# A change to a kernel

A Trainium2 kernel in raw Bass. Each change is traced through the code before it is run; then its result is given, and at the end why.

## The inputs

From the reference program:

~~~python
kernel_name = 'mk_conv_preact_d2_conv_nhwc384_r2_4deea0'
~~~

The reference program's inputs, by name, type and shape:

~~~text
x: float32 [16, 56, 56, 192]
L0_conv_W_attn: float32 [192, 54]
L0_conv_b_attn: float32 [54]
L0_conv_W_v: float32 [192, 192]
L0_conv_b_v: float32 [192]
L0_conv_W_proj: float32 [192, 192]
L0_conv_b_proj: float32 [192]
L1_conv_qkv_weight: float32 [576, 192]
L1_conv_qkv_bias: float32 [576]
L1_conv_proj_weight: float32 [192, 192]
L1_conv_proj_bias: float32 [192]
L1_conv_rel_pos_bias_table: float32 [169, 12]
~~~

## The kernel

This version passes the check below. Parts that the changes do not touch are left out, as marked.

~~~python
from contextlib import ExitStack
import numpy as np
import concourse.bass as bass
from concourse import mybir
F32 = mybir.dt.float32
BF16 = mybir.dt.bfloat16
ALU = mybir.AluOpType
ACT = mybir.ActivationFunctionType
AX = mybir.AxisListType
B, H, W, C = 16, 56, 56, 192
HALF = C // 2
EPS = 1e-5
GROUP = C // 32
OHEADS, KK = 6, 9
LOGITS = OHEADS * KK
LP = 66
HK = LOGITS // 2
SPLITS = 3
ROWS = 8
CHUNKS = H // ROWS
CT = ROWS * W
TT = 112
NT = CT // TT
REPS = 2 * KK
PROJECT_SLOTS = (7, 8, 9, 11, 12, 14)
RING = 6
PADD = 6
WS, SHIFT = 7, 3
NH, HD = 12, 16
NW = W // WS
N = WS * WS
RT = NW * N
PAIRS = NW // 2
SLOT = 64
HH = NH // 2
NTAB = 2 * WS - 1
XP = W + SHIFT
ONE = 1
QKV = 8
STEP_TILES = ((0, 1, 2), (3, 4, 5), (6, 7), ())
BDMA = HH * 2
def mixer(nc, x, wa, ba, wv, bv, wp, bp, wqkv, bqkv, wo, bo, table, sel_in, gmat_in, mask_in, out):
    ctx = ExitStack()
    with ctx:
        def sb(name, shape, dt=F32):
            return ctx.enter_context(nc.sbuf_tensor(name, shape, dt))
        def sem(name):
            return ctx.enter_context(nc.semaphore(name))
        ident = sb("ident", [128, 128])
        identb = sb("identb", [128, 128], BF16)
        gmat = sb("gmat", [HALF, HALF])
        self32 = sb("self32", [HK * SPLITS, KK * HALF])
        sel = sb("sel", [HK * SPLITS, KK, HALF], BF16)
        wa_s = sb("wa_s", [HALF, 2, LOGITS])
        ba_s = sb("ba_s", [LOGITS, 1])
        wv_s = sb("wv_s", [HALF, 2, C])
        wp_s = sb("wp_s", [HALF, 2, C])
        bias = sb("bias", [HALF, 7, 2])
        bout = sb("bout", [HALF, 2])
# ... lines 60 to 65 left out
        xa = sb("xa", [HALF, 2, XP, XP])
# ... lines 67 to 88 left out
        prod = sb("prod", [HALF, RING, CT])
        ptail = sb("ptail", [HALF, 3, CT])
        psum_p = sb("psum_p", [HALF, CT])
        y0 = sb("y0", [HALF, 2, CT])
# ... lines 93 to 95 left out
        ks = sb("ks", [HALF, 2, RT])
        kbd = sb("kbd", [HALF, 2, 2, HH, RT // 2])
# ... lines 98 to 107 left out
        P = ctx.enter_context(nc.psum_tensor("P", [128, 8, 512], F32))
# ... lines 109 to 125 left out
        rep_mm = sem("rep_mm"); prod_ok = sem("prod_ok"); tail_ok = sem("tail_ok"); padd_ok = sem("padd_ok")
        o_mm = sem("o_mm"); x1_kept = sem("x1_kept"); x1_stat = sem("x1_stat"); x1_wrap = sem("x1_wrap")
        xw_ok = sem("xw_ok"); xr_ok = sem("xr_ok"); qkv_mm = sem("qkv_mm"); qkv_kept = sem("qkv_kept")
        k_in = [sem("k_in0"), sem("k_in1")]; v_in = sem("v_in")
        sc_mm = sem("sc_mm"); t_add = sem("t_add"); t_max = sem("t_max"); t_sub = sem("t_sub")
        p_exp = sem("p_exp"); p_sum = sem("p_sum"); p_rec = sem("p_rec"); p_norm = sem("p_norm")
# ... lines 132 to 134 left out
        counted = [x_turned, g_table, x_kept, x_stat, g_agg, g_mean, g_dev, g_sq, g_var, g_std,
                   g_rstd, g_ready, xn_ok, l_mm, l_kept, l_turned, v_mm, v_kept, s_max,
                   s_sub, s_exp, s_sum, s_rec, s_norm, sp_hi, sp_rest, sp_mid, sp_low,
                   a_turned, a_kept, rep_mm, prod_ok, tail_ok, padd_ok, o_mm, x1_kept, x1_stat,
                   x1_wrap, xw_ok, xr_ok, qkv_mm, qkv_kept, v_in, sc_mm, t_add, t_max,
                   t_sub, p_exp, p_sum, p_rec, p_norm, p_turned, p_kept, y_mm, y_kept,
                   out_mm, res_kept, out_ok, *x_in, *k_in, *out_in]
        block = ctx.enter_context(nc.Block())
        def x_load(sp, i, c, slot):
            src = x[bass.ds(i * (H * W) + c * CT, CT), :].rearrange("(t p) n -> p t n", p=TT)
            return sp.dma_start(xin[:, slot, :, :], src)
        NCONST = 20
        @block.sync
        def _(sp):
            def load_bias(j, v):
                for h in range(2):
                    sp.dma_start(bias[:, j, h:h + 1], v[h * HALF:(h + 1) * HALF].rearrange("(p a) -> p a", a=1)
                                 ).then_inc(consts_in, 16)
            sp.dma_start(wn, wqkv.rearrange("(b p) n -> p b n", p=HALF)).then_inc(consts_in, 16)
            sp.dma_start(wno, wo.rearrange("(b p) n -> p b n", p=HALF)).then_inc(consts_in, 16)
            sp.dma_start(wa_s[:], wa.rearrange("(h p) n -> p h n", p=HALF)).then_inc(consts_in, 16)
            sp.dma_start(wv_s[:], wv.rearrange("(h p) n -> p h n", p=HALF)).then_inc(consts_in, 16)
            sp.dma_start(wp_s[:], wp.rearrange("(h p) n -> p h n", p=HALF)).then_inc(consts_in, 16)
            sp.dma_start(gmat[:], gmat_in).then_inc(consts_in, 16)
            sp.dma_start(self32[:], sel_in).then_inc(consts_in, 16)
# ... lines 160 to 167 left out
            for s in range(2):
                for r in range(WS):
                    p0 = s * SLOT + r * WS
                    src = bass.AP(tensor=table.tensor, offset=table.offset + r * NTAB * NH,
                                  ap=[[NH, WS], [NTAB * NH, WS], [1, WS * NH]])
                    dst = ts_[p0:p0 + WS, 0, :].rearrange("p (a b) -> p a b", a=WS)
# ... lines 174 to 178 left out
            with sp.Fori(0, B) as i:
                after = sp.snap((i + 1) % B)
                sp.wait_ge(x_turned, ONE + 2 * CHUNKS * (i + 1))
                for c in range(2):
                    x_load(sp, after, c, c).then_inc(x_in[c], 16)
                def spread_k(w, d):
                    R = NW * i + w
                    made = sp.to_reg(ONE + QKV * R + 2)
                    used = sp.to_reg(ONE + 2 * PAIRS * R
                                     + (0 if isinstance(w, int) and w == 0 else 4 * d + 4 - 2 * PAIRS))
                    sp.wait_ge(qkv_kept, made)
                    sp.wait_ge(sc_mm, used)
                    for h in range(2):
                        for m in range(HH):
                            sp.dma_start(kbd[HD * m:HD * m + HD, d, h, m, :],
                                         ks[HD * m:HD * m + HD, h, d * (RT // 2):(d + 1) * (RT // 2)]
                                         ).then_inc(k_in[d], 16)
                def spread_v(w, par):
                    R = NW * i + w
                    made = sp.to_reg(ONE + QKV * (R + 1))
                    used = sp.to_reg(ONE + (PAIRS * NW * i if isinstance(w, int) and w < 2 else PAIRS * (R - 1)))
                    sp.wait_ge(qkv_kept, made)
                    sp.wait_ge(y_mm, used)
                    for s in range(2):
                        for e in range(2):
                            sp.dma_start(vbd[N * e:N * e + N, par, s::2, :],
                                         vs[N * s:N * s + N, :, e, :]).then_inc(v_in, 16)
                def store(w, p):
                    R = NW * i + w
                    sp.wait_ge(out_ok, ONE + PAIRS * R + p + 1)
                    row = WS * w + SHIFT + 2 * p
                    if isinstance(w, int):
                        row %= H
                    n = min(TT, RT - TT * p)
                    sp.dma_start(out[bass.ds(i * (H * W) + row * W, n), :], ot[0:n, p, :]
                                 ).then_inc(out_in[p], 16)
                def row_dmas(w, par, first, last, loads):
# ... lines 216 to 249 left out
        def _(pe):
# ... lines 251 to 267 left out
            pe.wait_ge(w_cast, 1)
            def stay_warm(n, bank=7):
                for _ in range(n):
                    mm(P[:, bank, :], identb[:], junk[:], start=True, stop=True)
            def group_norm(g, bank, idle, between=(None, None)):
                stay_warm(idle[0], bank)
                pe.wait_ge(g_agg, ONE + 3 * (g + 1))
                mm(P[0:HALF, 6, 0:2], gmat[:], mv[:, :, 0], start=True, stop=True).then_inc(g_mean, 1)
                if between[0]:
                    between[0]()
                stay_warm(idle[1], bank)
                pe.wait_ge(g_sq, ONE + g + 1)
                mm(P[0:HALF, 6, 2:4], gmat[:], gsq[:], start=True, stop=True).then_inc(g_var, 1)
                if between[1]:
                    between[1]()
                stay_warm(idle[2], bank)
            def turn_x(h, slot):
                for t in range(NT):
                    last = turn(P[0:HALF, h, t * TT:(t + 1) * TT],
                                xin[:, slot, t, h * HALF:(h + 1) * HALF], ident[0:TT, 0:TT])
                last.then_inc(x_turned, 1)
# ... lines 289 to 296 left out
            with pe.Fori(0, B) as i:
                def logits(G, h):
                    if h == 0:
                        pe.wait_ge(xn_ok, ONE + 2 * G + 2)
                        pe.wait_ge(l_kept, ONE + G)
                    last = mm(P[0:LOGITS, 2, 0:CT], wa_s[:, h, :], xn[:, h, :], start=(h == 0), stop=(h == 1))
                    if h == 1:
                        last.then_inc(l_mm, 1)
                def values(G, m, h):
                    last = mm(P[0:HALF, m, 0:CT], wv_s[:, h, m * HALF:(m + 1) * HALF], xn[:, h, :],
                              start=(h == 0), stop=(h == 1))
                    if h == 1:
                        last.then_inc(v_mm, 1)
                def turn_logits(G):
                    pe.wait_ge(l_kept, ONE + G + 1)
                    pe.wait_ge(s_sub, ONE + G)
                    for t in range(NT):
                        last = turn(P[0:TT, 3, t * LP:(t + 1) * LP], lg[:, t * TT:(t + 1) * TT],
                                    ident[0:LP, 0:LP])
                    last.then_inc(l_turned, 1)
                def turn_weights(G):
                    pe.wait_ge(sp_low, ONE + G + 1)
                    pe.wait_ge(a_kept, ONE + G)
                    bank = P[0:HK * SPLITS, 4, :].bitcast(BF16)
                    for h in range(2):
                        for t in range(NT):
                            last = turn(bank[:, h * CT + t * TT:h * CT + (t + 1) * TT],
                                        asp[:, 2 * t + h, :, :].rearrange("p s k -> p (s k)"),
                                        identb[0:TT, 0:TT])
                    last.then_inc(a_turned, 1)
                def project(G, c, m, part):
                    if m == 0 and part == 0:
                        pe.wait_ge(padd_ok, ONE + 2 * PADD * (G + 1))
                    if part < 2:
                        mm(P[0:HALF, m, 0:CT], wp_s[:, part, m * HALF:(m + 1) * HALF], y0[:, part, :],
                           start=(part == 0), stop=False)
                    else:
                        mm(P[0:HALF, m, 0:CT], ident[0:HALF, 0:HALF], xa[:, m, bass.ds(c * ROWS, ROWS), 0:W],
                           start=False, stop=True).then_inc(o_mm, 1)
                def outlook(c, first, last_chunk):
                    G = CHUNKS * i + c
                    side = []
                    def prepare_next():
                        return [lambda: (logits(G + 1, 0), logits(G + 1, 1)),
                                lambda: (pe.wait_ge(x1_kept, ONE + (2 * G if first else 2 * G - 2)),
                                         values(G + 1, 0, 0)),
                                lambda: turn_logits(G + 1), lambda: values(G + 1, 0, 1),
                                lambda: values(G + 1, 1, 0), lambda: values(G + 1, 1, 1)]
                    if not last_chunk:
                        side += prepare_next()
                    if not first:
                        for m in range(2):
                            for part in range(3):
                                def step(m=m, part=part):
                                    if part == 0:
                                        if not last_chunk:
                                            pe.wait_ge(v_kept, ONE + 2 * (G + 1) + m + 1)
                                    project(G - 1, c - 1, m, part)
                                slot = PROJECT_SLOTS[3 * m + part]
                                side += [None] * (slot - len(side)) + [step]
                    side += [None] * (REPS - len(side))
                    if not last_chunk:
                        side[13] = lambda: turn_weights(G + 1)
                    filler = range(6 if first or last_chunk else 15, REPS)
                    if not first:
                        pe.wait_ge(prod_ok, ONE + REPS * G - 2)
                        stay_warm(5, 5)
                    pe.wait_ge(a_kept, ONE + G + 1)
                    par = (c % 2) * 2 * CT
                    for h in range(2):
                        src = at[:, bass.ds(par + h * CT, CT)]
                        for k in range(KK):
                            n = h * KK + k
                            if n >= 3:
                                pe.wait_ge(prod_ok, ONE + REPS * G + n - 2)
                            elif first:
                                pe.wait_ge(prod_ok, ONE + REPS * G)
                            else:
                                pe.wait_ge(prod_ok, ONE + REPS * G + n - 2)
                            if n in filler:
                                stay_warm(1, 5 + n % 3)
                            mm(P[0:HALF, 5 + n % 3, 0:CT], sel[:, k, :], src, start=True, stop=True
                               ).then_inc(rep_mm, 1)
                            if side[n]:
                                side[n]()
                G0 = CHUNKS * i
                logits(G0, 0)
                logits(G0, 1)
                values(G0, 0, 0)
                turn_logits(G0)
                values(G0, 0, 1)
                values(G0, 1, 0)
                values(G0, 1, 1)
                stay_warm(28)
                turn_weights(G0)
                stay_warm(10)
                pe.wait_ge(v_kept, ONE + 2 * G0 + 2)
                outlook(0, True, False)
                with pe.Fori(1, CHUNKS - 1) as c:
                    outlook(c, False, False)
                outlook(CHUNKS - 1, False, True)
                pe.wait_ge(x1_kept, ONE + 2 * (G0 + CHUNKS - 1))
                for m in range(2):
                    for part in range(3):
                        project(G0 + CHUNKS - 1, CHUNKS - 1, m, part)
                group_norm(2 * i + 1, 7, (6, 3, 12))
                def qkv(w, par, j):
                    R = NW * i + w
                    if j == 0:
                        pe.wait_ge(xw_ok, ONE + 2 * R + 2)
                    if j >= 2:
                        pe.wait_ge(qkv_kept, ONE + QKV * R + j - 1)
                    elif not (isinstance(w, int) and w == 0):
                        pe.wait_ge(qkv_kept, ONE + QKV * R + j - 1)
                        if not (isinstance(w, int) and w == 1):
                            pe.wait_ge(x_kept, ONE + 2 * (CHUNKS * (i + 1) + w - 3) + j + 1)
                    for h in range(2):
                        if j < 4:
                            col = C * (1 - j // 2) + (j % 2) * HALF
                            last = mm(P[0:HALF, j % 2, 0:RT], wt[:, h, col:col + HALF], xw[:, par, h, :],
                                      start=(h == 0), stop=(h == 1))
                        else:
                            p = j - 4
                            last = mm(P[0:2 * N, j % 2, 0:C], xw[:, par, h, p * 2 * N:(p + 1) * 2 * N],
                                      wt[:, h, 2 * C:3 * C], start=(h == 0), stop=(h == 1))
                    last.then_inc(qkv_mm, 1)
                def scores(w, par, p):
                    R = NW * i + w
                    Q = PAIRS * R + p
                    if p % 2 == 0:
                        pe.wait_ge(k_in[p // 2], ONE + 16 * BDMA * (R + 1))
                    if p == 0:
                        pe.wait_ge(qkv_kept, ONE + QKV * R + 4)
# ... lines 430 to 439 left out
                def turn_probs(w, p):
                    Q = PAIRS * (NW * i + w) + p
                    pe.wait_ge(p_norm, ONE + Q + 1)
                    for b in range(2):
                        if not (isinstance(w, int) and w == 0 and p == 0):
                            pe.wait_ge(p_kept, ONE + 2 * Q + b - 1)
                        for c in range(3):
                            hp = 3 * b + c
                            last = turn(P[0:2 * N, 4 + b, c * 128:(c + 1) * 128],
                                        ps_[:, p % 2, hp * 2 * N:(hp + 1) * 2 * N], ident[:])
                        last.then_inc(p_turned, 1)
                def attend(w, par, p):
                    R = NW * i + w
                    Q = PAIRS * R + p
# ... lines 454 to 465 left out
                def project_out(w, par, p):
                    R = NW * i + w
# ... lines 468 to 479 left out
                def turn_next(w, par, half, last_row):
                    R = NW * i + w
                    slot = 1 - par
                    pe.wait_ge(x_in[slot], ONE + 16 * ((4 - slot) * (i + 1) + half + 1))
                    pe.wait_ge(qkv_kept, ONE + QKV * (R + (1 if last_row else 2)))
                    for h in range(2):
                        turn_x(h, slot)
# ... lines 487 to 518 left out
        def _(act):
            go = nc.scalar.activation
            for b in range(8):
# ... lines 522 to 529 left out
                ins.then_inc(w_kept, 1)
            def load_table(n, func):
                act.wait_ge(g_table, ONE + n)
                go(table_t[:], eps_s[:], func).then_inc(g_table, 1)
            def deviation(g):
                act.wait_ge(g_var, ONE + g + 1)
                go(gstd[:], P[0:HALF, 6, 2:4], ACT.Sqrt, bias=eps_s[:]).then_inc(g_std, 1)
            act.wait_ge(zeroed, 9)
            act.wait_ge(wscaled, 1)
            act.wait_ge(bout_ok, 1)
            def keep_x(image, c):
                for h in range(2):
                    act.wait_ge(x_turned, ONE + 2 * (CHUNKS * image + c) + h + 1)
                    go(xa[:, h, bass.ds(c * ROWS, ROWS), 0:W],
                       P[0:HALF, h, 0:CT].rearrange("p (r n) -> p r n", n=W), ACT.Copy).then_inc(x_kept, 1)
            for c in range(CHUNKS):
                keep_x(0, c)
            load_table(0, ACT.Sqrt)
            deviation(0)
            with act.Fori(0, B) as i:
                def normalize(G, c):
                    for h in range(2):
                        if h == 0:
                            act.wait_ge(l_mm, ONE + G)
                            act.wait_ge(v_mm, ONE + 2 * G)
                        go(xn[:, h, :].rearrange("p (r n) -> p r n", n=W), xa[:, h, bass.ds(c * ROWS, ROWS), 0:W],
                           ACT.Identity, bias=gb[:, h:h + 1], scale=ga[:, h:h + 1]).then_inc(xn_ok, 1)
                def keep_logits(G):
                    act.wait_ge(l_mm, ONE + G + 1)
                    act.wait_ge(l_turned, ONE + G)
                    go(lg[0:LOGITS, :], P[0:LOGITS, 2, 0:CT], ACT.Identity, bias=ba_s[:]).then_inc(l_kept, 1)
                def keep_values(G, c, m):
                    act.wait_ge(v_mm, ONE + 2 * G + m + 1)
                    go(vpad[:, m, bass.ds(c * ROWS + 1, ROWS), 1:W + 1],
                       P[0:HALF, m, 0:CT].rearrange("p (r n) -> p r n", n=W), ACT.Identity,
                       bias=bias[:, 0, m:m + 1]).then_inc(v_kept, 1)
                def exps(G):
                    act.wait_ge(s_sub, ONE + G + 1)
                    act.wait_ge(s_norm, ONE + G)
                    go(sex[:], ssh[:], ACT.Exp).then_inc(s_exp, 1)
                by_half = lambda ap: ap.rearrange("p (n k) -> p n k", k=HK)
                def split_hi(G):
                    act.wait_ge(s_norm, ONE + G + 1)
                    act.wait_ge(a_turned, ONE + G)
                    go(asp[:, :, 0, :], by_half(sa[:]), ACT.Copy).then_inc(sp_hi, 1)
                def split_mid(G):
                    act.wait_ge(sp_rest, ONE + G + 1)
                    go(asp[:, :, 1, :], by_half(srest[:]), ACT.Copy).then_inc(sp_mid, 1)
                def keep_weights(G, c, clamp):
                    act.wait_ge(a_turned, ONE + G + 1)
                    act.wait_ge(rep_mm, ONE + (REPS * G if clamp else REPS * (G - 1)))
                    go(at[:, bass.ds((c % 2) * 2 * CT, 2 * CT)],
                       P[0:HK * SPLITS, 4, :].bitcast(BF16)[:, 0:2 * CT], ACT.Copy).then_inc(a_kept, 1)
                def keep_x1(G, c):
                    for m in range(2):
                        act.wait_ge(o_mm, ONE + 2 * G + m + 1)
                        go(xa[:, m, bass.ds(c * ROWS, ROWS), 0:W],
                           P[0:HALF, m, 0:CT].rearrange("p (r n) -> p r n", n=W), ACT.Identity,
                           bias=bias[:, 1, m:m + 1]).then_inc(x1_kept, 1)
                def outlook(c, first, last_chunk):
                    G = CHUNKS * i + c
                    if not last_chunk:
                        keep_logits(G + 1)
                        keep_values(G + 1, c + 1, 0)
                        exps(G + 1)
                        keep_values(G + 1, c + 1, 1)
                        split_hi(G + 1)
                        split_mid(G + 1)
                        if not (isinstance(c, int) and c == CHUNKS - 2):
                            normalize(G + 2, c + 2)
                    if not first:
                        keep_x1(G - 1, c - 1)
                    if not last_chunk:
                        keep_weights(G + 1, c + 1, first)
                G0 = CHUNKS * i
                act.wait_ge(g_ready, ONE + 2 * (2 * i + 1))
                normalize(G0, 0)
                load_table(4 * i + 1, ACT.Exp)
                keep_logits(G0)
                keep_values(G0, 0, 0)
                exps(G0)
                keep_values(G0, 0, 1)
                split_hi(G0)
                split_mid(G0)
                normalize(G0 + 1, 1)
                keep_weights(G0, 0, True)
                outlook(0, True, False)
                with act.Fori(1, CHUNKS - 2) as c:
                    outlook(c, False, False)
                outlook(CHUNKS - 2, False, False)
                outlook(CHUNKS - 1, False, True)
                keep_x1(G0 + CHUNKS - 1, CHUNKS - 1)
                act.wait_ge(x1_kept, ONE + 2 * CHUNKS * (i + 1))
                for h in range(2):
                    go(xa[:, h, 0:H, W:XP], xa[:, h, 0:H, 0:SHIFT], ACT.Copy).then_inc(x1_wrap, 1)
                act.wait_ge(x1_wrap, ONE + 4 * i + 2)
                for h in range(2):
                    go(xa[:, h, H:XP, :], xa[:, h, 0:SHIFT, :], ACT.Copy).then_inc(x1_wrap, 1)
                load_table(4 * i + 2, ACT.Sqrt)
                deviation(2 * i + 1)
                load_table(4 * i + 3, ACT.Exp)
                def keep_qkv(w, par, j):
                    R = NW * i + w
                    act.wait_ge(qkv_mm, ONE + QKV * R + j + 1)
                    if j == 0:
                        for d in range(2):
                            act.wait_ge(k_in[d], ONE + 16 * BDMA * R)
                    if j == 4:
                        act.wait_ge(v_in, ONE + 64 * R)
                    h = j % 2
                    if j < 2:
                        ins = go(ks[:, h, :], P[0:HALF, h, 0:RT], ACT.Identity, bias=bias[:, 3, h:h + 1])
                    elif j < 4:
                        ins = go(qs[:, par, h, 0:RT], P[0:HALF, h, 0:RT], ACT.Identity, bias=bias[:, 6, h:h + 1])
                    else:
                        dst = vs[:, j - 4, :, :].rearrange("p a (c e d) -> p a c e d", e=2, d=HD)
                        src = P[0:2 * N, h, 0:C].rearrange("p (c e d) -> p c e d", e=2, d=HD)
                        go(dst[:, 0, :, 0, :], src[:, :, 0, :], ACT.Copy)
                        ins = go(dst[:, 1, :, 1, :], src[:, :, 1, :], ACT.Copy)
                    ins.then_inc(qkv_kept, 1)
                def exp_pair(w, p):
                    Q = PAIRS * (NW * i + w) + p
                    act.wait_ge(t_sub, ONE + Q + 1)
                    early = isinstance(w, int) and w == 0 and p < 2
                    act.wait_ge(p_turned, ONE + (2 * Q - 2 * p if early else 2 * Q - 2))
                    go(ps_[:, p % 2, :], ts_[:, p % 2, :], ACT.Exp).then_inc(p_exp, 1)
                def keep_probs(w, p):
                    Q = PAIRS * (NW * i + w) + p
                    for b in range(2):
                        act.wait_ge(p_turned, ONE + 2 * Q + b + 1)
                        if b == 0:
                            early = isinstance(w, int) and w == 0 and p < 2
                            act.wait_ge(y_mm, ONE + (Q - p if early else Q - 1))
                        src = P[0:2 * N, 4 + b, 0:384].rearrange("p (c s n) -> p c s n", c=3, s=2)[:, :, :, 0:N]
                        go(pt[:, p % 2, 3 * b:3 * b + 3, :, :], src, ACT.Copy).then_inc(p_kept, 1)
                def keep_residual(w, p):
                    R = NW * i + w
                    n = min(TT, RT - TT * p)
                    act.wait_ge(out_mm, ONE + PAIRS * R + p + 1)
                    act.wait_ge(out_in[p], ONE + 16 * R)
                    go(ot[0:n, p, :], P[0:n, 7, C:2 * C], ACT.Copy).then_inc(res_kept, 1)
# ... lines 671 to 700 left out
        def _(dve):
# ... lines 702 to 704 left out
            nc.vector.tensor_copy(sel[:].rearrange("p k n -> p (k n)"), self32[:]).then_inc(w_cast, 1)
            ts(bias[:, 6, :], bias[:, 2, :], HD ** -0.5, None, ALU.mult).then_inc(wscaled, 1)
            dve.wait_ge(rel_in, 16 * (1 + 2 * WS))
            for v in range(4):
                tt(relb[:, v, :].rearrange("p (h k) -> p h k", h=NH),
                   rel_raw[:, ::-1, :].rearrange("p k h -> p h k"),
                   mask_s[:, v, :].unsqueeze(1).to_broadcast([128, NH, N]), ALU.add).then_inc(rel_ok, 1)
            dve.wait_ge(bout_mm, 1)
            tt(bout[:], P[0:HALF, 4, 0:2], bias[:, 5, :], ALU.add).then_inc(bout_ok, 1)
            dve.wait_ge(rel_ok, 4)
            dve.wait_ge(bout_ok, 1)
            def group_norm(g, stat, n, between=(None, None, None)):
                dve.wait_ge(stat, ONE + n)
                nc.vector.memset(fence[:], 0.0).then_inc(g_agg, 1)
                for h in range(2):
                    nc.vector.bn_aggr(mv[:, h, :], stats[:, h, :, :].rearrange("p c s -> p (c s)")).then_inc(g_agg, 1)
                if between[0]:
                    between[0]()
                dve.wait_ge(g_agg, ONE + 3 * (g + 1))
                dve.wait_ge(g_mean, ONE + g + 1)
                tt(gdev[:], mv[:, :, 0], P[0:HALF, 6, 0:2], ALU.subtract).then_inc(g_dev, 1)
                nc.vector.tensor_copy(gmean[:], P[0:HALF, 6, 0:2]).then_inc(g_dev, 1)
                dve.wait_ge(g_dev, ONE + 3 * g + 2)
                tt(gdev[:], gdev[:], gdev[:], ALU.mult).then_inc(g_dev, 1)
                dve.wait_ge(g_dev, ONE + 3 * g + 3)
                tt(gsq[:], gdev[:], mv[:, :, 1], ALU.add).then_inc(g_sq, 1)
                if between[1]:
                    between[1]()
                dve.wait_ge(g_std, ONE + g + 1)
                nc.vector.reciprocal(ga[:], gstd[:]).then_inc(g_rstd, 1)
                dve.wait_ge(g_rstd, ONE + g + 1)
                nc.vector.scalar_tensor_tensor(out=gb[:], in0=gmean[:], scalar=-1.0, in1=ga[:],
                                               op0=ALU.mult, op1=ALU.mult).then_inc(g_ready, 2)
                if between[2]:
                    between[2]()
            def stat_x(image, c):
                for h in range(2):
                    dve.wait_ge(x_kept, ONE + 2 * (CHUNKS * image + c) + h + 1)
                    nc.vector.bn_stats(stats[:, h, bass.ds(c, 1), :].rearrange("p a s -> p (a s)"),
                                       xa[:, h, bass.ds(c * ROWS, ROWS), 0:W]).then_inc(x_stat, 1)
            for c in range(CHUNKS):
                stat_x(0, c)
            group_norm(0, x_stat, 2 * CHUNKS)
            with dve.Fori(0, B) as i:
                by_head = lambda ap: ap.rearrange("p (n k) -> p n k", k=KK)
                by_tile = lambda ap: ap.rearrange("p (t h) -> p t h", t=NT)
                def soft_shift(G):
                    dve.wait_ge(l_turned, ONE + G + 1)
                    logit = P[0:TT, 3, 0:NT * LP].rearrange("p (t l) -> p t l", t=NT)[:, :, 0:LOGITS].rearrange(
                        "p t (h k) -> p t h k", k=KK)
                    red(by_tile(smx[:]), logit, AX.X, ALU.max).then_inc(s_max, 1)
                    dve.wait_ge(s_max, ONE + G + 1)
                    dve.wait_ge(s_exp, ONE + G)
                    tt(ssh[:].rearrange("p (t h k) -> p t h k", t=NT, k=KK), logit,
                       by_tile(smx[:]).unsqueeze(3).to_broadcast([TT, NT, OHEADS, KK]), ALU.subtract).then_inc(s_sub, 1)
                def soft_sum(G):
                    dve.wait_ge(s_exp, ONE + G + 1)
                    red(ssum[:], by_head(sex[:]), AX.X, ALU.add).then_inc(s_sum, 1)
                    dve.wait_ge(s_sum, ONE + G + 1)
                    dve.wait_ge(s_norm, ONE + G)
                    nc.vector.reciprocal(srec[:], ssum[:]).then_inc(s_rec, 1)
                def stat_x1(G, c):
                    for m in range(2):
                        dve.wait_ge(x1_kept, ONE + 2 * G + m + 1)
                        nc.vector.bn_stats(stats[:, m, bass.ds(c, 1), :].rearrange("p a s -> p (a s)"),
                                           xa[:, m, bass.ds(c * ROWS, ROWS), 0:W]).then_inc(x1_stat, 1)
                def outlook(c, first, last_chunk):
                    G = CHUNKS * i + c
                    dve.wait_ge(v_kept, ONE + 2 * (G + 1))
                    for h in range(2):
                        for k in range(KK):
                            n = h * KK + k
                            di, dj = k // 3, k % 3
                            dve.wait_ge(rep_mm, ONE + REPS * G + n + 1)
                            if k < RING:
                                dst = prod[:, k, :]
                                if h == 0 and first:
                                    dve.wait_ge(padd_ok, ONE + 2 * PADD * G)
                                else:
                                    dve.wait_ge(padd_ok, ONE + 2 * PADD * G + PADD * (h - 1) + max(k, 1))
                            else:
                                dst = ptail[:, k - RING, :]
                                if k == RING:
                                    dve.wait_ge(padd_ok, ONE + 2 * PADD * G + PADD * h)
                            if di == 2 and dj == 0 and not last_chunk:
                                dve.wait_ge(v_kept, ONE + 2 * (G + 1) + h + 1)
                            tt(dst.rearrange("p (r n) -> p r n", n=W),
                               P[0:HALF, 5 + n % 3, 0:CT].rearrange("p (r n) -> p r n", n=W),
                               vpad[:, h, bass.ds(c * ROWS + di, ROWS), dj:dj + W], ALU.mult).then_inc(prod_ok, 1)
                            if not last_chunk and n == 3:
                                soft_shift(G + 1)
                            if not last_chunk and n == 6:
                                soft_sum(G + 1)
                        dve.wait_ge(prod_ok, ONE + REPS * G + h * KK + KK)
                        tt(ptail[:, 0, :], ptail[:, 0, :], ptail[:, 1, :], ALU.add).then_inc(tail_ok, 1)
                        dve.wait_ge(tail_ok, ONE + 4 * G + 2 * h + 1)
                        tt(ptail[:, 0, :], ptail[:, 0, :], ptail[:, 2, :], ALU.add).then_inc(tail_ok, 1)
                    if not first:
                        stat_x1(G - 1, c - 1)
                G0 = CHUNKS * i
                soft_shift(G0)
                soft_sum(G0)
                outlook(0, True, False)
                with dve.Fori(1, CHUNKS - 1) as c:
                    outlook(c, False, False)
                outlook(CHUNKS - 1, False, True)
                stat_x1(G0 + CHUNKS - 1, CHUNKS - 1)
                group_norm(2 * i + 1, x1_stat, 2 * CHUNKS * (i + 1))
                dve.wait_ge(x1_wrap, ONE + 4 * (i + 1))
                dve.wait_ge(g_ready, ONE + 2 * (2 * i + 2))
                def stage_norm(w, par, h):
                    R = NW * i + w
                    dve.wait_ge(qkv_mm, ONE + (QKV * NW * i if isinstance(w, int) and w < 2 else QKV * (R - 1)))
                    rows = xa[:, h, bass.ds(WS * w + SHIFT, WS), SHIFT:XP].rearrange("p r (j c) -> p j r c", c=WS)
                    ts(xw[:, par, h, :].rearrange("p (j r c) -> p j r c", r=WS, c=WS), rows,
                       ga[:, h:h + 1], gb[:, h:h + 1], ALU.mult, ALU.add).then_inc(xw_ok, 1)
                def stage_residual(w, par, h):
                    R = NW * i + w
                    dve.wait_ge(out_mm, ONE + (PAIRS * NW * i if isinstance(w, int) and w < 2 else PAIRS * (R - 1)))
                    ts(xr[:, par, h, :].rearrange("p (r n) -> p r n", n=W),
                       xa[:, h, bass.ds(WS * w + SHIFT, WS), 0:W], bout[:, h:h + 1], None,
                       ALU.add).then_inc(xr_ok, 1)
                def score_max(w, p, bottom):
                    Q = PAIRS * (NW * i + w) + p
                    kind = 2 * bottom + (p == PAIRS - 1)
                    early = isinstance(w, int) and w == 0 and p < 2
                    dve.wait_ge(p_exp, ONE + (Q - p if early else Q - 1))
                    for h in range(2):
                        dve.wait_ge(sc_mm, ONE + 2 * Q + h + 1)
                        cols = slice(h * HH * N, (h + 1) * HH * N)
                        tt(ts_[:, p % 2, cols], P[:, 2 + h, 0:HH * N], relb[:, kind, cols], ALU.add).then_inc(t_add, 1)
                    dve.wait_ge(t_add, ONE + 2 * Q + 2)
                    red(mx[:, p % 2, :], ts_[:, p % 2, :].rearrange("p (h k) -> p h k", h=NH), AX.X,
                        ALU.max).then_inc(t_max, 1)
                def prob_sum(w, p):
                    Q = PAIRS * (NW * i + w) + p
                    early = isinstance(w, int) and w == 0 and p < 2
                    dve.wait_ge(p_norm, ONE + (Q - p if early else Q - 1))
                    dve.wait_ge(p_exp, ONE + Q + 1)
                    red(sm[:, p % 2, :], ps_[:, p % 2, :].rearrange("p (h k) -> p h k", h=NH), AX.X,
                        ALU.add).then_inc(p_sum, 1)
                    dve.wait_ge(p_sum, ONE + Q + 1)
                    nc.vector.reciprocal(rc[:, p % 2, :], sm[:, p % 2, :]).then_inc(p_rec, 1)
                def keep_y(w, par, p):
                    R = NW * i + w
                    Q = PAIRS * R + p
                    dve.wait_ge(y_mm, ONE + Q + 1)
                    if p == 0:
                        dve.wait_ge(out_mm, ONE + (PAIRS * NW * i if isinstance(w, int) and w < 2 else PAIRS * (R - 1)))
                    for h in range(2):
                        src = P[0:HALF, 6, h * 2 * N:(h + 1) * 2 * N].rearrange("p (s r c) -> p s r c", s=2, c=WS)
# ... lines 856 to 865 left out
                def finish(w, p):
                    R = NW * i + w
                    n = min(TT, RT - TT * p)
                    dve.wait_ge(res_kept, ONE + PAIRS * R + p + 1)
                    tt(ot[0:n, p, :], ot[0:n, p, :], P[0:n, 7, 0:C], ALU.add).then_inc(out_ok, 1)
                def window_row(w, par, first, last_row):
                    bottom = last_row
# ... lines 873 to 908 left out
        def _(pool):
            pool.memset(ident[:], 0.0).then_inc(idents, 1)
            pool.wait_ge(idents, 1)
            pool.affine_select(out=ident[:], in_=ident[:], compare_op=ALU.not_equal, fill=1.0, base=0,
                               pattern=[[-1, 128]], channel_multiplier=1).then_inc(idents, 1)
            pool.wait_ge(idents, 2)
            pool.tensor_copy(identb[:], ident[:]).then_inc(idents, 1)
            for s in counted:
                pool.sem_inc(s, ONE)
            pool.memset(kbd[:], 0.0).then_inc(zeroed, 1)
            pool.memset(vbd[:], 0.0).then_inc(zeroed, 1)
            pool.memset(lg[:], 0.0).then_inc(zeroed, 1)
# ... lines 921 to 926 left out
            pool.memset(eps_s[:], EPS).then_inc(zeroed, 1)
            tt = nc.gpsimd.tensor_tensor
            by_head = lambda ap: ap.rearrange("p (n k) -> p n k", k=KK)
            by_half = lambda ap: ap.rearrange("p (n k) -> p n k", k=HK)
            with pool.Fori(0, B) as i:
                def soft_split(G, step):
                    if step == 0:
                        pool.wait_ge(sp_low, ONE + G)
                        pool.wait_ge(s_rec, ONE + G + 1)
                        tt(by_head(sa[:]), by_head(sex[:]),
                           srec[:].unsqueeze(2).to_broadcast([TT, NT * OHEADS, KK]), ALU.mult).then_inc(s_norm, 1)
                    elif step == 1:
                        pool.wait_ge(sp_hi, ONE + G + 1)
                        tt(by_half(srest[:]), by_half(sa[:]), asp[:, :, 0, :], ALU.subtract).then_inc(sp_rest, 1)
                    else:
                        pool.wait_ge(sp_mid, ONE + G + 1)
                        tt(asp[:, :, 2, :], by_half(srest[:]), asp[:, :, 1, :], ALU.subtract).then_inc(sp_low, 1)
                def outlook(c, last_chunk):
                    G = CHUNKS * i + c
                    for h in range(2):
                        A = 2 * PADD * G + PADD * h
                        D = REPS * G + KK * h
                        pool.wait_ge(padd_ok, ONE + A)
                        pool.wait_ge(prod_ok, ONE + D + 2)
                        tt(psum_p[:], prod[:, 0, :], prod[:, 1, :], ALU.add).then_inc(padd_ok, 1)
                        for k in range(2, RING):
                            pool.wait_ge(prod_ok, ONE + D + k + 1)
                            pool.wait_ge(padd_ok, ONE + A + k - 1)
                            tt(psum_p[:], psum_p[:], prod[:, k, :], ALU.add).then_inc(padd_ok, 1)
                            if h == 0 and k >= RING - 3 and not last_chunk:
                                soft_split(G + 1, k - (RING - 3))
                        pool.wait_ge(tail_ok, ONE + 4 * G + 2 * h + 2)
                        pool.wait_ge(padd_ok, ONE + A + PADD - 1)
                        pool.wait_ge(o_mm, ONE + 2 * G)
                        tt(y0[:, h, :], psum_p[:], ptail[:, 0, :], ALU.add).then_inc(padd_ok, 1)
                G0 = CHUNKS * i
                for step in range(3):
                    soft_split(G0, step)
                outlook(0, False)
                with pool.Fori(1, CHUNKS - 1) as c:
                    outlook(c, False)
                outlook(CHUNKS - 1, True)
                per_head = lambda ap: ap.rearrange("p (h k) -> p h k", h=NH)
                spread = lambda ap: ap.unsqueeze(2).to_broadcast([128, NH, N])
                def shift_pair(w, p):
                    Q = PAIRS * (NW * i + w) + p
                    pool.wait_ge(t_max, ONE + Q + 1)
                    tt(per_head(ts_[:, p % 2, :]), per_head(ts_[:, p % 2, :]), spread(mx[:, p % 2, :]),
                       ALU.subtract).then_inc(t_sub, 1)
                def normalize_pair(w, p):
                    Q = PAIRS * (NW * i + w) + p
                    pool.wait_ge(p_rec, ONE + Q + 1)
                    tt(per_head(ps_[:, p % 2, :]), per_head(ps_[:, p % 2, :]), spread(rc[:, p % 2, :]),
                       ALU.mult).then_inc(p_norm, 1)
                def window_row(w, last_row):
                    for p in range(PAIRS):
                        if p < 3:
                            normalize_pair(w, p + 1)
                        elif not last_row:
                            normalize_pair(w + 1, 0)
                        if p < 2:
                            shift_pair(w, p + 2)
                        elif not last_row:
                            shift_pair(w + 1, p - 2)
# ... lines 991 to 996 left out
_INS = ["x", "L0_conv_W_attn", "L0_conv_b_attn", "L0_conv_W_v", "L0_conv_b_v", "L0_conv_W_proj",
# ... lines 998 to 1019 left out
def kernel(**inputs):
# ... lines 1021 to 1024 left out
    for name in _INS:
# ... lines 1026 to 1029 left out
        args.append(nc.dram_tensor(f"in_{name}", a.shape, mybir.dt.from_np(a.dtype), kind="ExternalInput").ap())
    for name, a in _constants().items():
        arrays[f"in_{name}"] = a
        args.append(nc.dram_tensor(f"in_{name}", a.shape, mybir.dt.from_np(a.dtype), kind="ExternalInput").ap())
    args.append(nc.dram_tensor("out", (B * H * W, C), F32, kind="ExternalOutput").ap())
# ... lines 1035 to 1038 left out
~~~

## The check

Each version is built for the chip and then run in the instruction-level simulator with its race detector on. The run must end, and the outputs must be finite and agree with the reference within bounds. A version can fail by a data race, a semaphore race, a deadlock, NaN or inf, wrong values, a read of memory that it has not written, or a refusal by the build. The simulator fills memory that was never written with NaN and refuses most reads of bytes that still belong to an earlier tile.

## Change 1, to the kernel above

~~~diff
--- before.py
+++ after.py
@@ -25,6 +25,10 @@
 PROJECT_SLOTS = (7, 8, 9, 11, 12, 14)
 RING = 6
 PADD = 6
+OWN = (6, 5)
+OWN_LAST = (5, 4)
+TAILS = 2 * (KK - 1) - sum(OWN)
+TAILS_LAST = 2 * (KK - 1) - sum(OWN_LAST)
 WS, SHIFT = 7, 3
 NH, HD = 12, 16
 NW = W // WS
@@ -38,7 +42,7 @@
 ONE = 1
 QKV = 8
 STEP_TILES = ((0, 1, 2), (3, 4, 5), (6, 7), ())
-BDMA = HH * 2
+BDMA = HH
 def mixer(nc, x, wa, ba, wv, bv, wp, bp, wqkv, bqkv, wo, bo, table, sel_in, gmat_in, mask_in, out):
     ctx = ExitStack()
     with ctx:
@@ -144,6 +148,8 @@
             src = x[bass.ds(i * (H * W) + c * CT, CT), :].rearrange("(t p) n -> p t n", p=TT)
             return sp.dma_start(xin[:, slot, :, :], src)
         NCONST = 20
+        def tails(i, G):
+            return TAILS * G + (TAILS_LAST - TAILS) * i
         @block.sync
         def _(sp):
             def load_bias(j, v):
@@ -188,11 +194,10 @@
                                      + (0 if isinstance(w, int) and w == 0 else 4 * d + 4 - 2 * PAIRS))
                     sp.wait_ge(qkv_kept, made)
                     sp.wait_ge(sc_mm, used)
-                    for h in range(2):
-                        for m in range(HH):
-                            sp.dma_start(kbd[HD * m:HD * m + HD, d, h, m, :],
-                                         ks[HD * m:HD * m + HD, h, d * (RT // 2):(d + 1) * (RT // 2)]
-                                         ).then_inc(k_in[d], 16)
+                    for m in range(HH):
+                        sp.dma_start(kbd[HD * m:HD * m + HD, d, :, m, :],
+                                     ks[HD * m:HD * m + HD, :, d * (RT // 2):(d + 1) * (RT // 2)]
+                                     ).then_inc(k_in[d], 16)
                 def spread_v(w, par):
                     R = NW * i + w
                     made = sp.to_reg(ONE + QKV * (R + 1))
@@ -325,14 +330,16 @@
                                         identb[0:TT, 0:TT])
                     last.then_inc(a_turned, 1)
                 def project(G, c, m, part):
-                    if m == 0 and part == 0:
-                        pe.wait_ge(padd_ok, ONE + 2 * PADD * (G + 1))
-                    if part < 2:
-                        mm(P[0:HALF, m, 0:CT], wp_s[:, part, m * HALF:(m + 1) * HALF], y0[:, part, :],
-                           start=(part == 0), stop=False)
+                    if part == 0:
+                        mm(P[0:HALF, m, 0:CT], ident[0:HALF, 0:HALF], xa[:, m, bass.ds(c * ROWS, ROWS), 0:W],
+                           start=True, stop=False)
                     else:
-                        mm(P[0:HALF, m, 0:CT], ident[0:HALF, 0:HALF], xa[:, m, bass.ds(c * ROWS, ROWS), 0:W],
-                           start=False, stop=True).then_inc(o_mm, 1)
+                        if m == 0:
+                            pe.wait_ge(padd_ok, ONE + 2 * PADD * G + PADD * part)
+                        last = mm(P[0:HALF, m, 0:CT], wp_s[:, part - 1, m * HALF:(m + 1) * HALF],
+                                  y0[:, part - 1, :], start=False, stop=(part == 2))
+                        if part == 2:
+                            last.then_inc(o_mm, 1)
                 def outlook(c, first, last_chunk):
                     G = CHUNKS * i + c
                     side = []
@@ -396,8 +403,10 @@
                     outlook(c, False, False)
                 outlook(CHUNKS - 1, False, True)
                 pe.wait_ge(x1_kept, ONE + 2 * (G0 + CHUNKS - 1))
-                for m in range(2):
-                    for part in range(3):
+                for part in range(3):
+                    if part == 2:
+                        stay_warm(6)
+                    for m in range(2):
                         project(G0 + CHUNKS - 1, CHUNKS - 1, m, part)
                 group_norm(2 * i + 1, 7, (6, 3, 12))
                 def qkv(w, par, j):
@@ -618,6 +627,7 @@
                     outlook(c, False, False)
                 outlook(CHUNKS - 2, False, False)
                 outlook(CHUNKS - 1, False, True)
+                load_table(4 * i + 2, ACT.Sqrt)
                 keep_x1(G0 + CHUNKS - 1, CHUNKS - 1)
                 act.wait_ge(x1_kept, ONE + 2 * CHUNKS * (i + 1))
                 for h in range(2):
@@ -625,7 +635,6 @@
                 act.wait_ge(x1_wrap, ONE + 4 * i + 2)
                 for h in range(2):
                     go(xa[:, h, H:XP, :], xa[:, h, 0:SHIFT, :], ACT.Copy).then_inc(x1_wrap, 1)
-                load_table(4 * i + 2, ACT.Sqrt)
                 deviation(2 * i + 1)
                 load_table(4 * i + 3, ACT.Exp)
                 def keep_qkv(w, par, j):
@@ -770,6 +779,7 @@
                                            xa[:, m, bass.ds(c * ROWS, ROWS), 0:W]).then_inc(x1_stat, 1)
                 def outlook(c, first, last_chunk):
                     G = CHUNKS * i + c
+                    own = OWN_LAST if last_chunk else OWN
                     dve.wait_ge(v_kept, ONE + 2 * (G + 1))
                     for h in range(2):
                         for k in range(KK):
@@ -781,7 +791,8 @@
                                 if h == 0 and first:
                                     dve.wait_ge(padd_ok, ONE + 2 * PADD * G)
                                 else:
-                                    dve.wait_ge(padd_ok, ONE + 2 * PADD * G + PADD * (h - 1) + max(k, 1))
+                                    before = min(max(k, 1), (OWN[1] if h == 0 else own[0]) - 1)
+                                    dve.wait_ge(padd_ok, ONE + 2 * PADD * G + PADD * (h - 1) + before)
                             else:
                                 dst = ptail[:, k - RING, :]
                                 if k == RING:
@@ -796,9 +807,11 @@
                             if not last_chunk and n == 6:
                                 soft_sum(G + 1)
                         dve.wait_ge(prod_ok, ONE + REPS * G + h * KK + KK)
-                        tt(ptail[:, 0, :], ptail[:, 0, :], ptail[:, 1, :], ALU.add).then_inc(tail_ok, 1)
-                        dve.wait_ge(tail_ok, ONE + 4 * G + 2 * h + 1)
-                        tt(ptail[:, 0, :], ptail[:, 0, :], ptail[:, 2, :], ALU.add).then_inc(tail_ok, 1)
+                        rest = [prod[:, k, :] for k in range(own[h], RING)] + [ptail[:, 1, :], ptail[:, 2, :]]
+                        for n, term in enumerate(rest):
+                            if n > 0:
+                                dve.wait_ge(tail_ok, ONE + tails(i, G) + h * (KK - 1 - own[0]) + n)
+                            tt(ptail[:, 0, :], ptail[:, 0, :], term, ALU.add).then_inc(tail_ok, 1)
                     if not first:
                         stat_x1(G - 1, c - 1)
                 G0 = CHUNKS * i
@@ -943,19 +956,21 @@
                         tt(asp[:, :, 2, :], by_half(srest[:]), asp[:, :, 1, :], ALU.subtract).then_inc(sp_low, 1)
                 def outlook(c, last_chunk):
                     G = CHUNKS * i + c
+                    own = OWN_LAST if last_chunk else OWN
                     for h in range(2):
                         A = 2 * PADD * G + PADD * h
                         D = REPS * G + KK * h
                         pool.wait_ge(padd_ok, ONE + A)
                         pool.wait_ge(prod_ok, ONE + D + 2)
                         tt(psum_p[:], prod[:, 0, :], prod[:, 1, :], ALU.add).then_inc(padd_ok, 1)
-                        for k in range(2, RING):
+                        for k in range(2, own[h]):
                             pool.wait_ge(prod_ok, ONE + D + k + 1)
                             pool.wait_ge(padd_ok, ONE + A + k - 1)
-                            tt(psum_p[:], psum_p[:], prod[:, k, :], ALU.add).then_inc(padd_ok, 1)
+                            tt(psum_p[:], psum_p[:], prod[:, k, :], ALU.add
+                               ).then_inc(padd_ok, 1 if k < own[h] - 1 else PADD - k)
                             if h == 0 and k >= RING - 3 and not last_chunk:
                                 soft_split(G + 1, k - (RING - 3))
-                        pool.wait_ge(tail_ok, ONE + 4 * G + 2 * h + 2)
+                        pool.wait_ge(tail_ok, ONE + tails(i, G) + (KK - 1 - own[0] if h == 0 else 2 * (KK - 1) - sum(own)))
                         pool.wait_ge(padd_ok, ONE + A + PADD - 1)
                         pool.wait_ge(o_mm, ONE + 2 * G)
                         tt(y0[:, h, :], psum_p[:], ptail[:, 0, :], ALU.add).then_inc(padd_ok, 1)
~~~

### Trace

**Step 1. Hunks in order.**
- OWN, OWN_LAST, TAILS=16-11=5 and TAILS_LAST=16-9=7 are new. They set the split of the nine-term sum.
- BDMA goes from 12 to 6. It counts the DMAs on k_in.
- `tails(i, G)` is new, a base value for tail_ok.
- spread_k: six DMAs, each covering both h, into kbd from ks.
- project: the identity matmul comes first (part 0, start=True), then y0 halves 0 and 1. The padd_ok wait is split. Banks 0 and 1, semaphore o_mm.
- Final projection: part becomes the outer loop, with `stay_warm(6)` before part 2. Default bank 7.
- ACT: `load_table(4 * i + 2, ACT.Sqrt)` moves ahead of the last keep_x1 (g_table, table_t).
- DVE: the prod reuse wait is capped with `before`, and tail sums have variable length (tail_ok, ptail, prod).
- Pool: the loop runs to own[h], the last increment is larger where own[h] is 5 or 4, and the tail_ok wait has a new value.

**Step 2. spread_k.** The destination `kbd[HD*m:HD*m+HD, d, :, m, :]` is [16, 2, 196], and the source `ks[..., :, d*196:(d+1)*196]` is [16, 2, 196]. Partitions sit in dim 0 only. Each d gets 6×16=96 per row. PE waits `ONE + 16 * BDMA * (R + 1)` = 1+96(R+1), and ACT waits 1+96R before rewriting ks. Both follow BDMA, and both require the full count of all DMAs. The body of row_dmas is left out. The printed counts close.

**Step 3. tail_ok arithmetic.** Per half, `rest` has RING-own+2 terms. Normal chunk: h=0 gives 2, h=1 gives 3, sum 5. Last chunk: 3 and 4, sum 7. One image gives 7·5+7=42, and tails(1,8)=40+2=42. For i=1, c=7 (G=15): 75+2=77, and true history is 42+35=77. The DVE in-half wait for h=1 in the last chunk is base+3+n, where h=0 contributed 3. The Pool wait for h=0 is base+3, and for h=1 base+7. In the normal case they are base+2 and base+5. All match.

**Step 4. padd_ok arithmetic.** own=6: 1, then k=2..5 one each, reaching 5, and y0 makes 6. own=5: 1, 2, 3, then k=4 adds 6-4=2, reaching 5. own=4: 1, 2, then k=3 adds 3, reaching 5. The Pool wait A+5 before y0 is met in each case. soft_split needs k=3,4,5 at h=0 of a non-last chunk, where own[0]=6, so all three steps run.

**Step 5. Is prod overwritten before it is read?** After an own=5 half, DVE at k=4 waits for 4, first reached by the jump 3→5 that follows the read of prod[4]. At k=5 `before` is 4, and the Pool no longer reads prod[5]. DVE's own tail read it as the first term, and the following `dve.wait_ge(tail_ok, ... + n)` with n=1 confirms that instruction complete. After the own=4 half comes the next image's first chunk, which waits for the full 12G. In h=1 of the last chunk the previous own is 5, so the cap is 4. ptail at k=6 still waits for the preceding y0. These close.

**Step 6. project inside outlook.** Part 0 of m=0 now writes bank 0 before any padd_ok wait of its chunk. Could ACT still be reading that bank? In non-last chunks, `v_kept, ONE + 2 * (G + 1) + m + 1` precedes it. In the last chunk at slot 7, PE has waited prod_ok 18G+5. DVE issued those products after stat_x1(G-2), which waited x1_kept for both m. So keep_x1(G-2) is done. xa of chunk c-1 is overwritten only after o_mm. Each bank has one start=True, first, and its own bank, so no has_written bits of another group are cleared. Parts 1 and 2 wait for 12G'+6 and 12G'+12 at m=0, which covers m=1 later in PE order. y0 half 0 is not rewritten before o_mm 2G. This closes.

**Step 7. Deadlock?** Pool's y0 at chunk G needs o_mm 2G, given at slot 14. PE at n=14 needs product 12, i.e. h=1 k=3, which needs padd_ok 12G+3, before y0. No cycle.

**Step 8. ACT table load.** g_table order stays 4i+1, 4i+2, 4i+3. keep_x1 uses Identity and the wraps use Copy. The Trainium skill's page "ScalarE: Activation LUTs" says cheap functions such as copy and identity are in every set. No harm.

**Step 9. The final projection and bank 7.** Last chunk, G=7 for i=0. In outlook, replica n=17 goes to bank 5 + 17 % 3 = 7:
`mm(P[0:HALF, 5 + n % 3, 0:CT], sel[:, k, :], src, ...)`, after waiting prod_ok 1+126+15, so products 0..14 are finished. DVE product 17 reads P[0:96, 7, 0:448] after rep_mm 1+126+18.

After outlook PE waits x1_kept 1+14 (chunk 6's keep_x1, which depends on o_mm from slots 9 and 14, not on product 17). Part 0 has no further wait. Part 1, m=0 waits padd_ok 1+84+6=91, Pool's y0 of h=0. That depends on products 0..8, the h=0 tail and o_mm 14. Then `if part == 2: stay_warm(6)` runs `mm(P[:, bank, :], ...)` with bank=7, before project's part 2 wait of 1+84+12=97.

Does anything order product 17's read before these writes? prod_ok was last waited at 15 products. padd_ok 91 belongs to h=0. x1_kept 15 comes from ACT, whose keep_x1 follows only o_mm. None of these requires product 17. The old code waited for 1+12(G+1)=97 before any part, and padd_ok 97 needs the h=1 tail, issued after DVE's wait for all 18 products. That wait used to protect bank 7, including for group_norm's fillers, which still come after it.

So six junk matmuls may overwrite replica 17 before DVE reads it, or write while it reads. The Trainium skill's PSUM page states that a TensorE write and a VectorE read on one bank and quadrant at once raise PSUM_COLLISION.

**Step 10. Timing.** DVE has products 15, 16 and 17 left when PE issues replica 17. Product 15 (k=6, h=1) waits for the same padd_ok 91 (12G+6) that releases PE's part 1. So at value 91 DVE starts product 15 at the earliest, with 17 two instructions later. PE needs only two matmuls before bank 7. But replica 17 waits for product 14 only, which does not need 91, so PE gets there on time. The unordered write therefore lands ahead of product 17's read on essentially every schedule.

**Step 11. Weighing.** Counts, shapes and deadlock checks close. The one fault is the unguarded `stay_warm(6)` in bank 7 against DVE's read for n=17 of the last chunk, first met in image 0. Damaged values would follow, but the race detector should meet the unordered access first. Forecast: a data race on PSUM bank 7.

Verdict before the run: it fails with a data race (chance of passing: 4 in 100).

### Result

The version failed with a data race.

~~~text
PsumBankConflict: PSUM bank conflict (core 0): DVE READ(P) and the earlier PE WRITE(P) both use PSUM bank 7, partitions 0-31, and nothing orders them: the earlier instruction is PE instruction #504 and engine DVE is only synchronized with PE instructions through #494.
Prior Instruction I-1369 :  PE Matmult out=[dt.float32@P_set+3584:[[4096, 128], [1, 512]]] in=[dt.bfloat16@junk_set:[[512, 128], [1, 512]], dt.bfloat16@identb_set:[[128, 128], [1, 128]]] start_tensor_calc=True stop_tensor_calc=True tile_size=(128, 128) tile_position=(0, 0) 
Current Instruction I-4372 : DVE TensorTensor wait:S[rep_mm]>=R[DVE_tmp_4369] out=[dt.float32@ptail_set+896:[[1344, 96], [1, 448]]] in=[dt.float32@P_set+3584:[[4096, 96], [1, 448]], dt.float32@vpad_set+6266:[[6728, 96], [58, 8], [1, 56]]] op=AluOpType.mult  update:S[prod_ok]++1
~~~

## Trying a fix

Step 9 found it: the prior PE write is a `stay_warm(6)` filler (`junk`, `identb`, bank 7), the current DVE read product 17. Since `CHUNKS` is 7, its G is 6. PE needs `prod_ok` 1+18·7=127 before the fillers; waiting there keeps the split projection.

~~~diff
--- before.py
+++ after.py
@@ -406,4 +406,5 @@
                 for part in range(3):
                     if part == 2:
+                        pe.wait_ge(prod_ok, ONE + REPS * (G0 + CHUNKS))
                         stay_warm(6)
                     for m in range(2):
~~~

The wait asks for all 18 products of the image's last chunk, so no bank 7 read is pending when the fillers write. All replicas are already issued, and products 15 to 17 need only Pool's first-half `y0`, whose `o_mm` count PE gave earlier; no cycle follows. The next `prod_ok` increments need next-image replicas, issued after this wait. What remains is a fault in the attention phase that the early stop hid; the printed `BDMA` counts close. Chance of passing: 90 in 100.

The patched version passed the check.

The run confirms that the added wait removes the race and that no later fault shows in the simulator; the patched version was not run on a chip. It cures the fault. The fillers can no longer overlap products 15 to 17, while the split projection stays. By the printed lines `stay_warm(6, 2)` would also be ordered, though it was not run: PE's last `l_kept` wait in `turn_logits` covers ACT's last read of bank 2.

## Why change 1 failed

A TensorE write into a PSUM bank and quadrant must be ordered, by a wait or a chain of waits, after the last access that another engine made to them. Before the change, `padd_ok, ONE + 2 * PADD * (G + 1)` stood before every part and implied all 18 products, because the second half's tail follows them. A chip could be harmed: by the Trainium skill's page "PSUM — Partial Sum Buffer", overlap raises PSUM_COLLISION and corrupts reads, and the code lets the replica be overwritten first.

The trace in hindsight. Step 9 decided it, with bank 7 and the filler ahead of part 2's wait; the message confirms that pair.

Step 7 is false where it says n=14 "needs product 12, i.e. h=1 k=3, which needs padd_ok 12G+3". The wait value is 18G+12 above ONE, so the last product needed is 11, h=1 k=2, whose reuse wait is 12G+2. The absence of a cycle stands.

Steps 3, 9 and 10 count eight chunks per image, but `CHUNKS = H // ROWS` is 7. In step 3 one image gives 6·5+7=37 tail increments, and tails(1, 7)=35+2=37, so the formula still closes; for i=1 the last chunk is c=6, G=13, with base 65+2=67 and history 37+30=67. In step 9 the last chunk of image 0 is G=6. Replica 17 there waits prod_ok 1+108+15, product 17 waits rep_mm 1+108+18, and the x1_kept wait is 13, met by chunk 5's keep_x1. The part 1 and part 2 waits on padd_ok are 79 and 85, not 91 and 97, and o_mm 14 should be 12. The value 91 in step 10 is likewise 79. The ordering argument is unchanged.

Step 10's "essentially every schedule" is an estimate that one run does not prove. The patched version, which adds one wait and changes nothing else, supports the conclusions of steps 2 to 8 as far as the simulator goes. Step 2 leaves the body of row_dmas to left-out lines.

To carry over. When a wait is split or moved later so that work can start earlier, list what the newly early instructions read and write, warm-up matmuls with a default bank included. Find for each the wait, or chain of waits, that covers the earlier conflicting accesses of other engines, in PSUM by bank and quadrant.
